# A change to a kernel

A Trainium2 kernel in raw Bass. Each change is traced through the code before it is run; then its result is given, and at the end why.

## The inputs

From the reference program:

~~~python
kernel_name = 'mk_lm_tower_d1_tok_ids256_r4_1c4cf9'
~~~

The reference program's inputs, by name, type and shape:

~~~text
x: int32 [8, 256]
L0_tok_byte_embed: float32 [64, 32]
L0_tok_channel_embed: float32 [4, 32]
L0_tok_start_token: float32 [32]
L0_tok_in_w: float32 [64, 32]
L0_tok_in_b: float32 [64]
L0_tok_conv_w: float32 [6, 64, 64, 3]
L0_tok_conv_b: float32 [6, 64]
L0_tok_pw_w: float32 [6, 64, 64]
L0_tok_pw_b: float32 [6, 64]
L0_tok_out1_w: float32 [64, 64]
L0_tok_out1_b: float32 [64]
L0_tok_out2_w: float32 [64, 64]
L0_tok_out2_b: float32 [64]
L0_attn_Q: float32 [8, 64, 64]
L0_attn_E: float32 [8, 64, 64]
L0_ffn_ln1_w: float32 [64]
L0_ffn_ln2_w: float32 [64]
L0_ffn_wq: float32 [64, 64]
L0_ffn_wk: float32 [32, 64]
L0_ffn_wv: float32 [32, 64]
L0_ffn_wo: float32 [64, 64]
L0_ffn_router_w: float32 [8, 64]
L0_ffn_w1: float32 [8, 170, 64]
L0_ffn_w2: float32 [8, 64, 170]
L0_ffn_w3: float32 [8, 170, 64]
~~~

## The kernel

This version passes the check below. Parts that the changes do not touch are left out, as marked.

~~~python
import concourse.bass as bass
from concourse import mybir
from contextlib import ExitStack
import numpy as np
B, T, C, V, EMB = 8, 256, 64, 64, 32
LAYERS, TAPS, PAD = 6, 3, 64
HEADS = 8
NH, NKV, HD = 4, 2, 16
NE, HID, MAIN = 8, 170, 128
REM = HID - MAIN
PAIRS, TILES, P = 4, 16, 128
RC = 3
CH = NE + RC
ORDER = (8, 0, 1, 2, 9, 3, 4, 5, 10, 6, 7)
PLACE = {j: i for i, j in enumerate(ORDER)}
# ... lines 16 to 19 left out
def tower(nc, x, tcn_w, tcn_b, out2_b, emb, in_b, attn_q, attn_e, qkv_w, wo_t, ln1, ln2, router,
          w1m, w1r, w3m, w3r, w2m, w2r, cos_t, sin_t, out):
    f32, f16, bf16, i32 = mybir.dt.float32, mybir.dt.float16, mybir.dt.bfloat16, mybir.dt.int32
# ... lines 23 to 27 left out
    with ctx:
# ... lines 29 to 32 left out
        banks = ctx.enter_context(nc.psum_tensor("bank", [P, 8, 512], f32))
        bank = [banks[:, i, :] for i in range(8)]
# ... lines 35 to 46 left out
        onehot = sb("onehot", [P, 4, T])
# ... lines 48 to 50 left out
        ids = idx[0:B, 0, :]
# ... lines 52 to 57 left out
        ident16 = sb("ident16", [P, P], f16)
# ... lines 59 to 65 left out
        h = sb("h", [P, TILES, V])
        cen = sb("cen", [P, 2, 4, V])
        sqr = sb("sqr", [P, 2, 4, V])
        ex = sb("ex", [P, 2, 4, V])
        stat = sb("stat", [P, 16, TILES])
        s2 = sb("s2", [P, 2, 4, V])
        shl = sb("shl", [P, 2, 4, 2, V], f16)
        qw = sb("qw", [P, 4, P])
        qwh = sb("qwh", [P, 2, 4, P], f16)
        ew = sb("ew", [P, 4, C])
        sTs = sb("sTs", [P, TILES, P], f16)
        shared = sb("shared", [P, 12288])
        sTd = shared[:, 0:2048].rearrange("p (x t) -> p x t", x=PAIRS)
# ... lines 79 to 84 stand in the diff
        hhx = shared[:, RING * 512:RING * 512 + CH * 512].bitcast(f16) \
            .rearrange("p (j w c) -> p j w c", j=CH, w=2)
        qT = sb("qT", [P, 2, 4, 512])
        oT = sb("oT", [P, 2, 4, P])
        oTx = sb("oTx", [P, 2, 2, 4, P], f16)
        ewx = sb("ewx", [P, 2, 4, C], f16)
        xf = sb("xf", [P, TILES, C])
        hx = sb("hx", [P, TILES, C])
        qkvw = sb("qkvw", [P, P])
        qkvh = sb("qkvh", [P, 2, P], f16)
        lns = sb("lns", [P, 2])
        WOH = 2 * C + 2
        NWO = 2 * WOH
# ... lines 98 to 100 left out
        hTs = sb("hTs", [P, TILES, P], f16)
# ... lines 102 to 105 left out
        selb = qst_row[0:B, 0:4 * P].rearrange("p (a c) -> p a c", c=P)
        idsb = qst_row[0:B, 4 * P:4 * P + T]
# ... lines 108 to 116 left out
        cenB = qw[:, 0:2, :].rearrange("p a (b v) -> p (a b) v", v=V)
        sqrB = sb("sqrB", [P, 4, V])
        hrB = qw[:, 2:4, :].rearrange("p a (b v) -> p (a b) v", v=V)
        shlB = sb("shlB", [P, 4, 2, V], f16)
        rw = sb("rw", [P, NE])
        rwh = sb("rwh", [P, 2, NE], f16)
        w1s = sb("w1s", [P, CH, P])
        w3s = qT[:, :, :, :].rearrange("p a b c -> p (a b c)")[:, 0:CH * P].rearrange("p (j c) -> p j c", c=P)
        w1h = sb("w1h", [P, 2, CH, P], f16)
        w3h = sb("w3h", [P, 2, CH, P], f16)
        w2h = sb("w2h", [P, 2, NE, C], f16)
        w2xh = sb("w2xh", [P, 2, NE, C], f16)
        w2in = hTs[:, :, :].rearrange("p a b -> p (a b)").bitcast(f32)
# ... lines 130 to 136 stand in the diff
        lowidx = sb("lowidx", [P, NE, NE])
        gate = sb("gate", [P, TILES, NE])
        sil = qT[:, :, 3, :]
        moe = qst[:, :, :, :, :, :].rearrange("p a b c d e -> p (a b c d e)")[:, 0:4 * 2 * NE * C].bitcast(f32) \
            .rearrange("p (k t e c) -> p k t e c", k=NE // 2, t=4, e=2)
        fin = L
        names = ["ld_tok", "ld_emb", "ld_tcn0", "ld_tcn1", "ld_lns", "ld_attn", "ld_ffn", "ld_w1", "ld_w3", "ld_w2", "stored", "wlow_ready", "high_cast", "lns_ready",
                 "gchain", "consts", "memz", "bd_zero", "vchain", "embc_ready", "table_ps", "table_ready",
                 "pads_ready", "ids_ready", "ids_ps", "selb_ready", "x0_ready", "onehot_ready", "emb_ps", "x_ready", "conv_ps", "hid_ready", "out_gelu", "pw_ps", "pw_gelu",
                 "out1_ps", "logits_ps", "logits_read", "lsub_ready", "exp_ready", "lsum_ready", "ln_ready",
                 "var_ready", "rstd_ready", "s_ready", "shl0_ready", "shl_ready", "h_ready", "tr32_ps", "tr16_ps",
                 "sTs_ready", "turned_ready", "carried_ps", "M_ps", "M_ready", "q_ps", "q_ready", "om_ps",
                 "om_ready", "seconds_ready", "o_ps", "o_ready", "o_high", "o_low", "e_ps", "h2_ready", "cen2_ready", "var2_ready", "rstd2_ready", "hr_ready", "hsplit_ready", "rq_ready", "v2_ready", "parts0_ready", "copies0_ready", "parts1_ready", "copies1_ready", "trh_ps", "hTs_ready", "qkv_ps", "rope_ready",
                 "parts2_ready", "v_ready", "split_ready", "stk_ps", "stk_ready", "p1_ps", "max_ready", "nms_ready",
                 "nmT_ps", "nmT_ready", "p2_ps", "exp2_ready", "y_ps", "yT_ready", "wo_ps", "x2_ready", "ym_ready",
# ... lines 152 to 158 stand in the diff
        STACK_B = {(1, 0): 6, (1, 1): 7, (2, 1): 8, (2, 2): 9, (3, 0): 10, (3, 1): 11, (4, 1): 12, (4, 2): 13,
                   (5, 0): 14, (5, 1): 15}
        RMS_SQUARE, RMS_ROWS = {4: 0, 5: 1, 7: 2}, {5: 0, 6: 1, 8: 2}
        GATE_STEPS = ((4, 5, 6, 7), (9, 14, 15, 18), (23, 25, 26, 29), (31, 34, 36, 37))
        ROUTE_BANK = ((1, 0), (1, 0), (2, 256), (2, 288))
        A_BANK, B_BANK, DOWN_BANK, SUM_BANK, LAST_BANK = (0, 4), (3, 5), (6, 1), 2, (0, 7)
        geP = bank[7][:, 0:256].rearrange("p (a i j) -> p a i j", a=4, j=NE)
        lP = bank[7][:, 256:288].rearrange("p (a e) -> p a e", a=4)
        sumP, recP = bank[7][:, 288:292], bank[7][:, 292:296]
        restP = bank[7][:, 296:328].rearrange("p (a e) -> p a e", a=4)
        def stack_bank(g):
            return g % 2 if g < 4 else 1
        block = ctx.enter_context(nc.Block())
        @block.sync
        def _(sp):
# ... lines 174 to 199 left out
            for wm, wr, ws, s in ((w1m, w1r, w1s, "ld_w1"), (w3m, w3r, w3s, "ld_w3")):
                for half in range(2):
                    q = slice(64 * half, 64 * half + 64)
                    sp.dma_start(ws[q, 0:NE, :], wm[:, :, :]).then_inc(S[s], 16)
                    sp.dma_start(ws[q, NE:CH - 1, 0:RC * REM],
                                 wr[:, 0:2 * RC, :].rearrange("c (k j) r -> c k (j r)", j=RC)).then_inc(S[s], 16)
                    sp.dma_start(ws[q, CH - 1, 0:2 * REM],
                                 wr[:, 2 * RC:NE, :].rearrange("c j r -> c (j r)")).then_inc(S[s], 16)
            sp.dma_start(w2s[:, :, :], w2m[:, :, :]).then_inc(S["ld_w2"], 16)
            for j in range(RC):
                sp.dma_start(w2x[REM * j:REM * j + REM, j:NE:RC, :], w2r[:, j:NE:RC, :]).then_inc(S["ld_w2"], 16)
# ... lines 211 to 229 left out
        def _(pool):
# ... lines 231 to 252 left out
            nc.gpsimd.memset(w1s[:, NE:CH, :], 0.0).then_inc(S["memz"], 1)
            nc.gpsimd.memset(w3s[:, NE:CH, :], 0.0).then_inc(S["memz"], 1)
            nc.gpsimd.memset(w2x[:, :, :], 0.0).then_inc(S["memz"], 1)
            pool.wait_ge(S["memz"], 3)
            nc.gpsimd.memset(Wb[64:P, :, 0:64], 0.0).then_inc(S["wt_zero_low"], 1)
            pool.wait_ge(S["wt_zero_low"], 1)
# ... lines 259 to 267 left out
            const(nc.gpsimd.tensor_copy(ident16[:, :], identf[:, :]))
# ... lines 269 to 288 left out
            const(nc.gpsimd.affine_select(out=lowidx[:, :, :], in_=lowidx[:, :, :], compare_op=ALU.is_gt, fill=0.0,
                                    base=0, pattern=[[1, NE], [-1, NE]], channel_multiplier=0))
            def split(dst, src, ready):
                link(nc.gpsimd.tensor_copy(dst[:, :, 0, :], src))
                nc.gpsimd.tensor_tensor(dst[:, :, 1, :], src, dst[:, :, 0, :], ALU.subtract).then_inc(S[ready], 1)
# ... lines 294 to 300 left out
            def first_split(p):
# ... lines 302 to 304 left out
                split(shl[:, p % 2, :, :, :], sd[:, p, :, 0, :], "shl_ready")
# ... lines 306 to 311 left out
                g4 = slice(4 * p, 4 * p + 4)
                pool.wait_ge(S["var2_ready"], p + 1)
                nc.gpsimd.tensor_tensor(stat[:, 13:15, g4], stat[:, 11:13, g4],
                                        neghalf[:, 0:4].unsqueeze(1).to_broadcast([P, 2, 4]), ALU.pow) \
                    .then_inc(S["rstd2_ready"], 1)
            def second_split(p):
                pool.wait_ge(S["hr_ready"], p + 1)
                if p:
                    pool.wait_ge(S["trh_ps"], p)
                split(shlB[:, :, :, :], hrB[:, :, :], "hsplit_ready")
            def third_root(p):
                inverse_root(8, 7, p, "ss_ready", "r2_ready")
            def third_split(p):
# ... lines 325 to 331 stand in the diff
                link(nc.gpsimd.tensor_tensor(m[:, :, 0:2, :], m[:, :, 0:2, :], m[:, :, 2:4, :], ALU.add))
                link(nc.gpsimd.tensor_tensor(m[:, :, 0, :], m[:, :, 0, :], m[:, :, 1, :], ALU.add))
                nc.gpsimd.tensor_tensor(x2[:, 2 * b:2 * b + 2, :], m[:, :, 0, :], xf[:, 2 * b:2 * b + 2, :],
                                        ALU.add).then_inc(S["x2_ready"], 1)
                pool.wait_ge(S["x2_ready"], b + 1)
            def both_rows(p):
                g4 = slice(4 * p, 4 * p + 4)
                nc.gpsimd.tensor_tensor(hx[:, g4, :], h[:, g4, :], x2[:, g4, :], ALU.add).then_inc(S["hx_ready"], 1)
                pool.wait_ge(S["hx_ready"], p + 1)
            def low_part(u):
                n_, i = u // CH, u % CH
                pool.wait_ge(S["hi_ready"], u + 1)
                if n_:
# ... lines 345 to 387 left out
            def pair_copies(p):
                d_ = qst[:, p % 2, :, :, :, :]
                q_, k_ = slice(0, 4), slice(4, 6)
                for i, (heads, dst, src) in enumerate(((q_, 1, 0), (q_, 2, 0), (q_, 4, 3), (k_, 3, 0), (k_, 5, 0),
# ... lines 392 to 444 left out
            for b in range(3, B):
                if b in RMS_ROWS:
                    third_split(RMS_ROWS[b])
                if b in RMS_SQUARE and b < B - 1:
                    third_root(RMS_SQUARE[b])
                head_sum(b - 1)
                if b % 2 == 0:
                    both_rows(b // 2 - 1)
            for u in range(PAIRS * CH):
                low_part(u)
                if u == 1:
                    third_root(2)
                if u == 4:
                    third_split(2)
                if u == 10:
# ... lines 460 to 466 stand in the diff
        @block.scalar
        def _(act):
            def conv_gelu(l, s):
                act.wait_ge(S["conv_ps"], 2 * l + s + 1)
                if l:
                    act.wait_ge(S["pw_ps"], 2 * (l - 1) + s + 1)
                nc.scalar.activation(hid1[:, 2 * s:2 * s + 2, :], banks[:, 2 * s:2 * s + 2, 0:T], ACT.Gelu,
                                     bias=bt[:, l:l + 1]).then_inc(S["hid_ready"], 1)
            def pw_gelu(l, s):
                act.wait_ge(S["pw_ps"], 2 * l + s + 1)
                if l:
                    act.wait_ge(S["x_ready"], 2 * (l - 1) + s + 1)
# ... lines 479 to 492 left out
            for p in range(PAIRS):
                act.wait_ge(S["emb_ps"], p + 1)
                nc.scalar.copy(Xp[:, p, PAD + 1:PAD + T], bank[p][:, 1:T]).then_inc(S["x0_ready"], 1)
            act.wait_ge(S["ld_tcn0"], 64)
            def high_parts(l):
# ... lines 498 to 503 left out
                elif l in (1, 2):
                    act.wait_ge(S["lns_ready"], 1)
                    act.wait_ge(S[("ld_w1", "ld_w3")[l - 1]], 96)
                    nc.scalar.mul((w1h, w3h)[l - 1][:, 0, :, :], (w1s, w3s)[l - 1][:, :, :], lns[:, 1:2]) \
# ... lines 508 to 512 left out
                elif l == 4:
                    act.wait_ge(S["ld_ffn"], 12 * 16)
                    nc.scalar.mul(qkvh[:, 0, :], qkvw[:, :], lns[:, 0:1]).then_inc(S["high_cast"], 1)
                    nc.scalar.mul(rwh[:, 0, :], rw[:, :], lns[:, 1:2]).then_inc(S["high_cast"], 1)
# ... lines 517 to 534 left out
            def turned_rows(p):
                act.wait_ge(S["tr32_ps"], p + 1)
                nc.scalar.copy(sTd[:, p, :], bank[0][:, :]).then_inc(S["turned_ready"], 1)
            def sixteen_turned(p):
                act.wait_ge(S["tr16_ps"], p + 1)
                nc.scalar.copy(sTs[:, 4 * p:4 * p + 4, :].rearrange("p a b -> p (a b)"),
                               bank[1][:, 0:256].bitcast(f16)).then_inc(S["sTs_ready"], 1)
            def outer_out(p):
                act.wait_ge(S["M_ps"], p + 1)
                nc.scalar.copy(Ms[:, p, :, :, :].rearrange("p b k j -> p (b k j)"), bank[1][:, 0:384]) \
                    .then_inc(S["M_ready"], 1)
            def first_seconds():
# ... lines 547 to 549 left out
                nc.scalar.copy(d_[:, :, 0:4, 3, :], t6[:, :, 0:4, :]).then_inc(S["seconds_ready"], 1)
                nc.scalar.copy(d_[:, :, 4:6, 1, :], t6[:, :, 4:6, :]).then_inc(S["seconds_ready"], 1)
            def q_out(p, a):
                act.wait_ge(S["q_ps"], 4 * p + a + 1)
                if p == 0 and a == 0:
                    act.wait_ge(S["wlow_ready"], 2)
# ... lines 556 to 559 left out
            def o_out(g):
# ... lines 561 to 569 left out
                nc.scalar.copy(oTx[:, g % 2, 0, :, :], oT[:, g % 2, :, :]).then_inc(S["o_high"], 1)
            def h_rows(p):
                act.wait_ge(S["trh_ps"], p + 1)
                nc.scalar.copy(hTs[:, 4 * p:4 * p + 4, :].rearrange("p a b -> p (a b)"),
                               bank[QKV_BANK[p]][:, 0:256].bitcast(f16)).then_inc(S["hTs_ready"], 1)
            def stacked(g):
                act.wait_ge(S["stk_ps"], g + 1)
                nc.scalar.copy(qkT[:, g, :, :].rearrange("p a b -> p (a b)"),
                               bank[stack_bank(g)][0:96, 0:384].bitcast(bf16)).then_inc(S["stk_ready"], 1)
            def first_copies():
                d_ = qst[:, 0, :, :, :, :]
                q_, k_ = slice(0, 4), slice(4, 6)
                for heads, dst, src, parts in ((q_, 1, 0, 1), (q_, 2, 0, 1), (k_, 3, 0, 1), (k_, 5, 0, 1), (q_, 4, 3, 2),
# ... lines 583 to 585 left out
                    nc.scalar.copy(d_[:, :, heads, dst, :], d_[:, :, heads, src, :]).then_inc(S["copies0_ready"], 1)
# ... lines 587 to 626 left out
                    stacked(2 * (g - TILES + 2))
                    stacked(2 * (g - TILES + 2) + 1)
                if g == 12:
                    first_seconds()
                    nc.scalar.activation(warm[:, :], vcol[:, :], ACT.Exp)
            def probs(b, u):
                act.wait_ge(S["p2_ps"], 3 * b + u + 1)
                if b >= 2:
                    act.wait_ge(S["y_ps"], b - 1)
                nc.scalar.activation(pT[:, b % 2, u, :], bank[5 + (3 * b + u) % 2][:, :],
                                     ACT.Exp).then_inc(S["exp2_ready"], 1)
            def y_rows(b):
                act.wait_ge(S["y_ps"], b + 1)
# ... lines 640 to 649 stand in the diff
                    .then_inc(S["rexp_ready"], 1)
            def router_tanh(p):
                act.wait_ge(S["rexp_in"], p + 1)
                nc.scalar.activation(lg[:, p, :, :], lg[:, p, :, :], ACT.Tanh, scale=1.0 / (16 * FFN_SCALE)) \
                    .then_inc(S["tanh_ready"], 1)
            def router_squares(p):
                act.wait_ge(S["eighth_ready"], p - 1)
                for i in range(3):
                    r = nc.scalar.activation(lg[:, p, :, :], lg[:, p, :, :], ACT.Square)
                    if i < 2:
                        r.then_inc(S["squared"], 1)
                        act.wait_ge(S["squared"], 2 * (p - 2) + i + 1)
                r.then_inc(S["rexp_ready"], 1)
            def last_pair_rows():
                act.wait_ge(S["qkv_ps"], PAIRS)
                nc.scalar.copy(rq[:, :, :].rearrange("p a c -> p (a c)"), bank[QKV_BANK[3]][:, :]) \
                    .then_inc(S["rq_ready"], 1)
            def second_copies():
                d_ = qst[:, 1, :, :, :, :]
                q_, k_ = slice(0, 4), slice(4, 6)
                for heads, dst, src, parts in ((q_, 1, 0, 1), (q_, 2, 0, 1), (k_, 3, 0, 1), (k_, 5, 0, 1), (q_, 4, 3, 3),
                                               (k_, 4, 1, 4)):
                    act.wait_ge(S["parts1_ready"], parts)
                    nc.scalar.copy(d_[:, :, heads, dst, :], d_[:, :, heads, src, :]).then_inc(S["copies1_ready"], 1)
            h_rows(2)
            second_copies()
            for b in range(B - 1):
# ... lines 677 to 680 left out
                if (b, 0) in STACK_B:
                    stacked(STACK_B[b, 0])
                if b == 6:
                    f_rows(0, 1)
                for u in range(3):
                    if u == 2 and b == 0:
                        stacked(4)
                        stacked(5)
                    if u == 2 and (b, 1) in STACK_B:
                        stacked(STACK_B[b, 1])
                    probs(b, u)
                    if u == 0 and b == 2:
# ... lines 693 to 698 stand in the diff
            probs(B - 1, 2)
            router_exp(0)
            router_exp(1)
            def high_part(u):
                n_, i = u // CH, u % CH
                act.wait_ge(S["hh_ready"], u + 1)
                if n_:
                    act.wait_ge(S["w2_ps"], 16 * (n_ - 1) + 4 * FREED[i] + 4)
                nc.scalar.copy(hhx[:, i, 0, :], hh[:, u % RING, :]).then_inc(S["hi_ready"], 1)
# ... lines 708 to 713 stand in the diff
                    router_tanh(2)
                if u == 21:
                    router_squares(2)
                if u == 23:
                    f_rows(3, SUM_BANK)
                if u == 26:
                    router_tanh(3)
                if u == 30:
                    router_squares(3)
                act.wait_ge(S["a_ps"], u + 1)
                if u >= 2:
                    act.wait_ge(S["hh_ready"], u - 1)
                nc.scalar.activation(sil[:, u % 2, :], bank[A_BANK[u % 2]][:, :], ACT.Silu,
                                     scale=1.0 / FFN_SCALE).then_inc(S["sil_ready"], 1)
# ... lines 728 to 731 left out
        def _(dve):
# ... lines 733 to 755 left out
            for p in range(PAIRS):
                dve.wait_ge(S["ids_ps"], p + 1)
                V_.tensor_scalar(onehot[:, p, 1:T], bank[6 + p // 2][:, T * (p % 2) + 1:T * (p % 2) + T], vcol[:, 0:1],
                                 None, ALU.is_equal).then_inc(S["onehot_ready"], 1)
            V_.memset(Wb[0:64, :, 64:P], 0.0).then_inc(S["wt_zero_high"], 1)
            def residual(l, s):
                dve.wait_ge(S["pw_gelu"], 2 * l + s + 1)
                dve.wait_ge(S["conv_ps"], 2 * l + s + 1)
                x_ = Xp[:, 2 * s:2 * s + 2, PAD:PAD + T]
                V_.tensor_tensor(x_, x_, hid2[:, 2 * s:2 * s + 2, :], ALU.add).then_inc(S["x_ready"], 1)
# ... lines 766 to 775 left out
            def low(hi_, lo_, src, scale):
                return V_.scalar_tensor_tensor(lo_, src, scale, hi_, ALU.mult, ALU.subtract)
# ... lines 778 to 782 left out
            def up_low(i):
                dve.wait_ge(S["lns_ready"], 1)
                dve.wait_ge(S["high_cast"], 3 + i)
                dst, src = ((w1h, w1s), (w3h, w3s))[i]
                low(dst[:, 0, :, :], dst[:, 1, :, :], src[:, :, :], lns[:, 1:2]).then_inc(S["wlow_ready"], 1)
                dve.wait_ge(S["wlow_ready"], i + 1)
            def down_low():
                for i, (dst, src) in enumerate(((w2h, w2s), (w2xh, w2x))):
# ... lines 791 to 793 left out
            def router_low():
                dve.wait_ge(S["high_cast"], 8)
                link(low(qkvh[:, 0, :], qkvh[:, 1, :], qkvw[:, :], lns[:, 0:1]))
                low(rwh[:, 0, :], rwh[:, 1, :], rw[:, :], lns[:, 1:2]).then_inc(S["wts_ready"], 1)
# ... lines 798 to 829 left out
            def centre(p, src, c_, q_, at, ready):
                g4 = slice(4 * p, 4 * p + 4)
                link(V_.tensor_reduce(stat[:, 2, g4], src, AX, ALU.add))
                link(V_.scalar_tensor_tensor(c_, bc4(stat[:, 2, g4]), -1.0 / V, src, ALU.mult, ALU.add))
                link(V_.tensor_tensor(q_, c_, c_, ALU.mult))
# ... lines 835 to 942 left out
            link(V_.tensor_copy(shl[:, 0, :, 0, :], sd[:, 0, :, 0, :]))
            V_.tensor_tensor(shl[:, 0, :, 1, :], sd[:, 0, :, 0, :], shl[:, 0, :, 0, :], ALU.subtract) \
# ... lines 945 to 989 left out
            def third_max(b, u):
                dve.wait_ge(S["p1_ps"], 3 * b + u + 1)
                g, h0, nh = (2 * b, 0, 4) if u == 0 else (2 * b + 1, 2 * (u - 1), 2)
                V_.tensor_reduce(nmx[:, g, h0:h0 + nh],
                                 bank[4 - (3 * b + u) % 2][:, :].rearrange("p (n s) -> p n s", n=nh),
                                 AX, ALU.max, negate=True).then_inc(S["max_ready"], 1)
            def max_split(b):
                dve.wait_ge(S["max_ready"], 3 * b + 3)
# ... lines 998 to 1005 left out
            def max_out(b):
# ... lines 1007 to 1009 left out
                V_.tensor_copy(nmT[:, b % 2, :, :].rearrange("p a b -> p (a b)"),
                               bank[0][:, 0:P].bitcast(bf16)).then_inc(S["nmT_ready"], 1)
            def shares(b):
# ... lines 1013 to 1015 left out
                for half, b_ in enumerate((2, 7)):
                    heads = slice(2 * half, 2 * half + 2)
                    tiles = bank[b_][:, 0:NWO].rearrange("p (a x) -> p a x", a=2)
# ... lines 1019 to 1025 left out
                dve.wait_ge(S["x2_ready"], 2 * p + 2)
                link(V_.tensor_tensor(sqr[:, 0, :, :], x2[:, g4, :], x2[:, g4, :], ALU.mult))
                link(V_.tensor_reduce(stat[:, 10, g4], sqr[:, 0, :, :], AX, ALU.add))
                V_.tensor_scalar(stat[:, 7, g4], stat[:, 10, g4], 1.0 / C, 1e-6, ALU.mult, ALU.add) \
                    .then_inc(S["ss_ready"], 1)
            def rms_rows(p):
                g4 = slice(4 * p, 4 * p + 4)
                dve.wait_ge(S["r2_ready"], p + 1)
                if p >= 2:
                    dve.wait_ge(S["fsplit_ready"], p - 1)
                V_.tensor_tensor(s2[:, p % 2, :, :], x2[:, g4, :], bc4(stat[:, 8, g4]), ALU.mult) \
                    .then_inc(S["fs_ready"], 1)
            def b8(ap):
# ... lines 1039 to 1046 stand in the diff
                l_ = lg[:, p, :, :]
                b_, c_ = ROUTE_BANK[p]
                ps = bank[b_][:, c_:c_ + 4 * NE].rearrange("p (a e) -> p a e", a=4)
                link(V_.tensor_reduce(stat[:, 10, g4], ps, AX, ALU.max))
                V_.tensor_tensor(l_, ps, b8(stat[:, 10, g4]), ALU.subtract).then_inc(S["rexp_in"], 1)
            def eighth_root(p):
                dve.wait_ge(S["tanh_ready"], p - 1)
                l_ = lg[:, p, :, :]
                link(V_.tensor_scalar(restP, l_, -1.0, 1.0, ALU.mult, ALU.add))
                link(V_.reciprocal(restP, restP))
                V_.scalar_tensor_tensor(l_, l_, 1.0, restP, ALU.add, ALU.mult).then_inc(S["eighth_ready"], 1)
            def both_ways(p):
                e_i = lg[:, p, :, :].unsqueeze(3).to_broadcast([P, 4, NE, NE])
                return lP.unsqueeze(2).to_broadcast([P, 4, NE, NE]), e_i
            def ranks(p):
                dve.wait_ge(S["rexp_ready"], p + 1)
                if p == 0:
                    dve.wait_ge(S["yT_ready"], B)
# ... lines 1065 to 1068 left out
            def ranks_even(p):
                e_j, e_i = both_ways(p)
                low = lowidx[:, :, :].unsqueeze(1).to_broadcast([P, 4, NE, NE])
# ... lines 1072 to 1103 left out
            for b in range(1, B):
                if b + 1 < B:
# ... lines 1106 to 1115 left out
                if b + 1 < B:
# ... lines 1117 to 1126 left out
            def downs(b_, tt):
                return bank[b_][:, :].rearrange("p (t e c) -> p t e c", t=4, e=2)[:, tt, :, :]
            def mix(n_, k, b_, tt=slice(0, 4)):
# ... lines 1130 to 1132 left out
                V_.tensor_tensor(moe[:, k, tt, :, :], downs(b_, tt), weights_of(n_, k, tt), ALU.mult) \
                    .then_inc(S["mix_ready"], 1)
            def weigh_odd(n_, k):
                tt, b_ = slice(0, 4), DOWN_BANK[1]
                dve.wait_ge(S["w2_ps"], 16 * n_ + 4 * k + 4)
                link(V_.tensor_tensor(downs(b_, tt), downs(b_, tt), weights_of(n_, k, tt), ALU.mult))
            def add_odd(n_, k):
                tt, b_ = slice(0, 4), DOWN_BANK[1]
                dve.wait_ge(S["mix_ready"], 2 * n_ + k // 2 + 1)
                V_.tensor_tensor(moe[:, k - 1, :, :, :], downs(b_, tt), moe[:, k - 1, :, :, :], ALU.add) \
# ... lines 1143 to 1161 left out
            def add_expert(k, e, t_, b_):
                g, n_ = TILES - 4 + t_, 2 * k + e
                return V_.scalar_tensor_tensor(fin[:, g, :], downs(b_, slice(t_, t_ + 1))[:, 0, e, :],
# ... lines 1165 to 1183 left out
            for u in range(PAIRS * CH):
# ... lines 1185 to 1187 left out
                dve.wait_ge(S["sil_ready"], u + 1)
                dve.wait_ge(S["b_ps"], u + 1)
                if u >= RING:
                    dve.wait_ge(S["lo_ready"], u - RING + 1)
                V_.scalar_tensor_tensor(hh[:, u % RING, :], bank[B_BANK[u % 2]][:, :], HH_SCALE / FFN_SCALE,
                                        sil[:, u % 2, :], ALU.mult, ALU.mult).then_inc(S["hh_ready"], 1)
                if u == 2:
                    shares(B - 1)
# ... lines 1196 to 1202 left out
                    add_odd(n_ - 1, 3)
                if n_ and i == 9:
                    result(n_ - 1)
                if i == (8 if n_ < PAIRS - 1 else 7):
                    mix(n_, 0, DOWN_BANK[0])
                if i == 10 and n_ < PAIRS - 1:
                    weigh_odd(n_, 1)
                if u == 3:
                    rms_rows(2)
                if u == 12:
                    rms_square(3)
                if u == 13:
# ... lines 1215 to 1221 stand in the diff
                if u == 28:
                    eighth_root(3)
                for p_, (first, second, third, fourth) in enumerate(GATE_STEPS):
                    if u == first:
                        ranks(p_)
                    if u == second:
                        ranks_even(p_)
                    if u == third:
                        ranks_end(p_)
                    if u == fourth:
                        gates(p_)
            last_rows_in()
# ... lines 1234 to 1237 left out
        def _(pe):
            def mm(out_, l_, r_, a, z, skip=False):
                return nc.tensor.matmul(out_, l_, r_, start=a, stop=z, skip_group_check=skip)
            pads = Xp[:, :, 0:PAD].bitcast(bf16)
            def keep_busy(n_, b_):
                for _i in range(n_):
                    mm(bank[b_][:, :].rearrange("p (a t) -> p a t", a=4), pads[:, 0, :], pads, True, True)
# ... lines 1245 to 1248 left out
            for p in range(PAIRS):
                mm(bank[6 + p // 2][:, T * (p % 2) + 1:T * (p % 2) + T], selb[:, p, :], idsb[:, 1:T], True, True) \
                    .then_inc(S["ids_ps"], 1)
            pe.wait_ge(S["embc_ready"], 1)
            mm(bank[4][:, 0:64], embc[:, :, :].rearrange("p a b -> p (a b)"), embp[:, V:2 * V], True, True)
            mm(bank[4][:, 64:65], inw2[:, :, :].rearrange("p a b -> p (a b)"), startc[:, :], True, True) \
# ... lines 1255 to 1257 left out
            for p in range(PAIRS):
                pe.wait_ge(S["onehot_ready"], p + 1)
                mm(bank[p][:, 1:T], table[:, :], onehot[:, p, 1:T], True, True).then_inc(S["emb_ps"], 1)
            lo_, hi_ = slice(0, 64), slice(64, P)
            def conv(l, s):
# ... lines 1263 to 1267 left out
                for k in range(TAPS):
                    at = PAD - (TAPS - 1 - k) * 2 ** l
                    w, a, z = (TAPS + 1) * l + k, k == 0, k == TAPS - 1
                    for rows_, b_ in ((lo_, 2 * s), (hi_, 2 * s + 1)):
                        for cols_, t_ in ((lo_, 2 * s), (hi_, 2 * s + 1)):
                            r = mm(bank[b_][cols_, 0:T], Wq[rows_, w, :], Xp[rows_, t_, at:at + T], a, z, True)
                r.then_inc(S["conv_ps"], 1)
            def pointwise(l, s):
# ... lines 1276 to 1278 left out
                for rows_, b_ in ((lo_, 4 + 2 * s), (hi_, 5 + 2 * s)):
                    for cols_, t_ in ((lo_, 2 * s), (hi_, 2 * s + 1)):
                        r = mm(bank[b_][cols_, 0:T], Wq[rows_, (TAPS + 1) * l + TAPS, :], hid1[rows_, t_, :], True, True, True)
                r.then_inc(S["pw_ps"], 1)
            def out1(p):
                pe.wait_ge(S["x_ready"], 2 * (LAYERS - 1) + p + 1)
                if p == 0:
                    pe.wait_ge(S["wt_zero_low"], 1)
                    pe.wait_ge(S["wt_zero_high"], 1)
                mm(bank[p][:, 0:T], Wb[:, 0, :], Xp[:, p, PAD:PAD + T], True, True) \
                    .then_inc(S["out1_ps"], 1)
            def logits(p):
                pe.wait_ge(S["out_gelu"], p + 1)
                for tt in range(2):
                    r = mm(bank[4 + p][:, P * tt:P * tt + P], hid1[:, p, P * tt:P * tt + P], Wb[:, 1, :],
# ... lines 1294 to 1317 left out
            def prep(p):
# ... lines 1319 to 1331 left out
                for a in range(4):
                    r = nc.tensor.transpose(bank[1][:, 64 * a:64 * a + 64].bitcast(f16),
                                            shl[:, p % 2, a, :, :].rearrange("p a b -> p (a b)"), ident16[:, :])
                r.then_inc(S["tr16_ps"], 1)
            def outer_sums(p):
# ... lines 1337 to 1341 left out
                for hf in range(2):
                    for k in range(3):
                        c0 = 64 * (3 * hf + k)
                        parts = [(2 * hf, 64 if k == 0 else P)] + ([(2 * hf + 1, 64)] if k == 2 else [])
                        prods = [(a, rows, x_, w_) for a, rows in parts for x_, w_ in ((0, 0), (0, 1), (1, 0))]
                        for i, (a, rows, x_, w_) in enumerate(prods):
                            for cols_ in (lo_, hi_):
                                r = mm(bank[1][cols_, c0:c0 + 64], shl[0:rows, p % 2, a, x_, :],
                                       shl[0:rows, p % 2, a, w_, :], i == 0, i == len(prods) - 1, True)
                r.then_inc(S["M_ps"], 1)
            def query(p, a):
# ... lines 1353 to 1370 left out
                rhs = sTs[:, 4 * p:4 * p + 4, :].rearrange("p a b -> p (a b)")
                for w in range(2):
                    r = mm(bank[QUERY_BANK[p][a]][:, :], qwh[:, w, a, :], rhs, w == 0, w == 1)
                r.then_inc(S["q_ps"], 1)
            def omega(g):
# ... lines 1376 to 1382 left out
                for x, rows_ in enumerate((lo_, hi_)):
                    for cc, cols_ in enumerate((lo_, hi_)):
                        t0 = P * (g % 4) + 64 * cc
                        r = mm(bank[4 + x][cols_, 0:256].rearrange("p (j t) -> p j t", j=4),
                               sTd[rows_, p, t0:t0 + 64], qT[rows_, p % 2, :, t0:t0 + 64], True, True, True)
                r.then_inc(S["om_ps"], 1)
            def carried(g, phase):
# ... lines 1390 to 1398 left out
                for x, rows_ in enumerate((lo_, hi_)):
# ... lines 1400 to 1406 left out
                    for h2, cols_ in enumerate((lo_, hi_)):
                        o = bank[6 + cc][cols_, P * x:P * x + P].rearrange("p (a t) -> p a t", a=2)
                        r = mm(o, Ms[rows_, p, (g // 2) % 2, k - 1, :], q_[:, :, h2, :], first, False, True)
                        if phase == 0:
                            r.then_inc(S["carried_ps"], 1)
            def attend(g):
# ... lines 1413 to 1415 left out
                for cc, rows_ in enumerate((lo_, hi_)):
                    o_ = om[rows_, g % 2, :].rearrange("p (a h t) -> p a h t", h=2, t=64)
                    for h2, cols_ in enumerate((lo_, hi_)):
                        r = mm(bank[6 + cc][cols_, 0:256].rearrange("p (a t) -> p a t", a=4), sd[rows_, p, g % 4, 0, :],
                               o_[:, :, h2, :], 2 * (g % 2) + cc == 0, True, True)
                r.then_inc(S["o_ps"], 1)
            def project(g):
# ... lines 1423 to 1427 left out
                for a in range(4):
                    for n, (x_, w_) in enumerate(((0, 0), (0, 1), (1, 0))):
                        r = mm(bank[2][:, 64 * (g % 4):64 * (g % 4) + 64], oTx[:, g % 2, x_, a, :], ewx[:, w_, a, :],
                               a == 0 and n == 0, a == 3 and n == 2)
                r.then_inc(S["e_ps"], 1)
            def rows(p):
# ... lines 1434 to 1436 left out
                b_ = bank[QKV_BANK[p]]
                for a in range(4):
                    r = nc.tensor.transpose(b_[:, 64 * a:64 * a + 64].bitcast(f16),
                                            shlB[:, a, :, :].rearrange("p a b -> p (a b)"), ident16[:, :])
                r.then_inc(S["trh_ps"], 1)
            def qkv(p):
# ... lines 1443 to 1445 left out
                for a in range(4):
                    for w in range(2):
                        r = mm(bank[QKV_BANK[p]][:, P * a:P * a + P], hTs[:, 4 * p + a, :], qkvh[:, w, :],
# ... lines 1449 to 1471 left out
            def scores_for_max(b, u):
# ... lines 1473 to 1479 left out
                if U >= 2:
                    pe.wait_ge(S["max_ready"], U - 1)
                o = bank[4 - U % 2]
                if u == 0:
                    mm(o[:, :], identb[:, :], mask_t[:, :, :].rearrange("p a b -> p (a b)"), True, False)
                    for n_ in range(NH):
                        r = mm(o[:, P * n_:P * n_ + P], qkT[:, 2 * b, n_, :], qkT[:, 2 * b, NH + n_ // 2, :],
                               False, n_ == NH - 1)
                else:
                    for i in range(2):
                        n_ = 2 * (u - 1) + i
                        mm(o[:, T * i:T * i + T].rearrange("p (a s) -> p a s", a=2),
                           qkT[:, 2 * b + 1, n_, :], qkT[:, 2 * b:2 * b + 2, NH + n_ // 2, :], True, False)
                        r = mm(o[:, T * i + P:T * i + T], identb[:, :], mask_t[:, 0, :], False, True)
                r.then_inc(S["p1_ps"], 1)
            def max_rows(b):
                pe.wait_ge(S["nms_ready"], b + 1)
                if b:
                    pe.wait_ge(S["nmT_ready"], b)
# ... lines 1499 to 1504 left out
            def scores_shifted(b, u):
                pe.wait_ge(S["nmT_ready"], b + 1)
# ... lines 1507 to 1511 left out
                if U >= 2:
                    pe.wait_ge(S["exp2_ready"], U - 1)
                o = bank[5 + U % 2]
                if u < 2:
                    for i in range(2):
                        n_ = 2 * u + i
                        ov_ = o[:, T * i:T * i + T].rearrange("p (a s) -> p a s", a=2)
                        mm(ov_, qkT[:, 2 * b, NH + n_ // 2, :], qkT[:, 2 * b:2 * b + 2, n_, :], True, False)
                        mm(ov_, selh[:, n_, :], nmT[:, b % 2, :, :], False, False)
                        r = mm(o[:, T * i:T * i + P], identb[:, :], mask_s[:, 0, :], False, True)
                else:
                    mm(o[:, :], identb[:, :], mask_s[:, :, :].rearrange("p a b -> p (a b)"), True, False)
                    for n_ in range(NH):
                        ov_ = o[:, P * n_:P * n_ + P]
                        mm(ov_, selh[:, n_, :], nmT[:, b % 2, 1, :], False, False)
                        r = mm(ov_, qkT[:, 2 * b + 1, NH + n_ // 2, :], qkT[:, 2 * b + 1, n_, :],
                               False, n_ == NH - 1)
                r.then_inc(S["p2_ps"], 1)
            def values(b):
                pe.wait_ge(S["exp2_ready"], 3 * b + 3)
# ... lines 1532 to 1540 left out
                for n_ in range(NH):
                    o = bank[7][32 * n_:32 * n_ + 32, 0:T]
                    c0 = T * (n_ % 2)
                    mm(o, vaug[:, 2 * b, n_ // 2, :], pT[:, b % 2, n_ // 2, c0:c0 + T], True, False)
                    r = mm(bank[7][32 * n_:32 * n_ + 32, P:T], vaug[:, 2 * b + 1, n_ // 2, :],
                           pT[:, b % 2, 2, P * n_:P * n_ + P], False, True)
                r.then_inc(S["y_ps"], 1)
            def out_rows(b):
                pe.wait_ge(S["yT_ready"], b + 1)
                if b:
                    pe.wait_ge(S["ym_ready"], 2 * b)
                else:
                    pe.wait_ge(S["h2_ready"], PAIRS)
                    pe.wait_ge(S["ld_ffn"], 12 * 16)
                for a in range(2):
                    for rows_, c0, b_ in ((lo_, 0, 2), (hi_, WOH, 7)):
                        r = mm(bank[b_][:, WOH * a:WOH * a + WOH], yT[rows_, b % 2, P * a:P * a + P],
# ... lines 1558 to 1564 stand in the diff
                    pe.wait_ge(S["rexp_in"], 1)
                elif p == 2:
                    pe.wait_ge(S["ym_ready"], TILES)
# ... lines 1568 to 1584 stand in the diff
            prep(0)
            pe.wait_ge(S["out_gelu"], PAIRS)
            keep_busy(3, 3)
            query(0, 0)
            query(0, 1)
            query(0, 2)
            query(0, 3)
            outer_sums(0)
            omega(0)
            pe.wait_ge(S["ld_attn"], 80)
            for g in range(TILES):
                p, s = g // 4, g % 4
                if g == 2:
# ... lines 1598 to 1647 left out
            for b in range(1, B - 1):
# ... lines 1649 to 1669 left out
            scores_shifted(B - 1, 0)
            f_transposed(1, 1)
            values(B - 2)
            scores_shifted(B - 1, 1)
            scores_shifted(B - 1, 2)
            out_rows(B - 2)
            routed(1, 1)
            def down(n_, k, t_):
# ... lines 1678 to 1683 left out
                if v == 0:
                    pe.wait_ge(S["exp2_ready"], 3 * B)
# ... lines 1686 to 1688 left out
                b_ = bank[DOWN_BANK[k % 2]]
# ... lines 1690 to 1693 left out
                for j, es in groups.items():
                    o = b_[:, P * t_ + C * (es[0] % 2):P * t_ + C * (es[-1] % 2) + C]
                    for n, (x_, w_) in enumerate(parts):
                        mm(o, hhx[:, PLACE[NE + j], x_, c],
                           w2xh[:, w_, es[0]:es[-1] + 1, :].rearrange("p e c -> p (e c)"), n == 0, False)
                    for e in es:
                        o = b_[:, P * t_ + C * (e % 2):P * t_ + C * (e % 2) + C]
                        for n, (x_, w_) in enumerate(parts):
                            r = mm(o, hhx[:, PLACE[e], x_, c], w2h[:, w_, e, :], False, e == es[-1] and n == 2)
                r.then_inc(S["w2_ps"], 1)
            def last_high():
                pe.wait_ge(S["hi_ready"], PAIRS * CH)
                pe.wait_ge(S["sil_ready"], PAIRS * CH)
                pe.wait_ge(S["gate_ready"], PAIRS)
                for t_ in range(4):
                    c, o = slice(P * t_, P * t_ + P), bank[LAST_BANK[t_ // 2]][:, P * t_:P * t_ + P]
                    for w_ in range(2):
                        mm(o, hhx[:, PLACE[NE + 2], 0, c], w2xh[:, w_, NE - 2:NE, :].rearrange("p e c -> p (e c)"),
                           t_ % 2 == 0 and w_ == 0, False)
                        for e in range(2):
                            mm(o[:, C * e:C * e + C], hhx[:, PLACE[NE - 2 + e], 0, c], w2h[:, w_, NE - 2 + e, :], False,
                               False)
            def last_low(t_):
                pe.wait_ge(S["lo_ready"], PAIRS * CH)
                c, o = slice(P * t_, P * t_ + P), bank[LAST_BANK[t_ // 2]][:, P * t_:P * t_ + P]
                mm(o, hhx[:, PLACE[NE + 2], 1, c], w2xh[:, 0, NE - 2:NE, :].rearrange("p e c -> p (e c)"), False, False)
                for e in range(2):
                    r = mm(o[:, C * e:C * e + C], hhx[:, PLACE[NE - 2 + e], 1, c], w2h[:, 0, NE - 2 + e, :], False,
                           t_ % 2 == 1 and e == 1)
                r.then_inc(S["w2_ps"], 1)
            def sum_up(n_, k):
                if n_ < 2 and k == 0:
                    pe.wait_ge(S["rexp_in"], 3 + n_)
                if n_ and k == 0:
                    pe.wait_ge(S["fin_ready"], 2 * n_)
                pe.wait_ge(S["added"], 2 * n_ + k // 2 + 1)
                for e in range(2):
                    r = mm(bank[SUM_BANK][:, 0:4 * C].rearrange("p (t c) -> p t c", c=C), identf[:, :],
                           moe[:, k, :, e, :],
                           k == 0 and e == 0, k == 2 and e == 1)
# ... lines 1734 to 1753 stand in the diff
                    out_rows(B - 1)
                if u == 10:
                    f_transposed(2, SUM_BANK)
                if u == 12:
                    routed(2, SUM_BANK)
                if u == 22:
                    f_transposed(3, SUM_BANK)
                if u == 24:
                    routed(3, SUM_BANK)
                if n_ and i in (0, 1):
                    down(n_ - 1, 2, 2 * i)
                    down(n_ - 1, 2, 2 * i + 1)
# ... lines 1766 to 1792 left out
def kernel(**inputs):
# ... lines 1794 to 1833 left out
    args.append(nc.dram_tensor("out_0_dram", (B, T, C), _mybir.dt.float32, kind="ExternalOutput").ap())
# ... lines 1835 to 1837 left out
~~~

## The check

Each version is built for the chip and then run in the instruction-level simulator with its race detector on. The run must end, and the outputs must be finite and agree with the reference within bounds. A version can fail by a data race, a semaphore race, a deadlock, NaN or inf, wrong values, a read of memory that it has not written, or a refusal by the build. The simulator fills memory that was never written with NaN and refuses most reads of bytes that still belong to an earlier tile.

## Change 1, to the kernel above

~~~diff
--- before.py
+++ after.py
@@ -79,6 +79,7 @@
         Ms = shared[:, 2048:3584].rearrange("p (x b k u) -> p x b k u", x=PAIRS, k=3, u=C)
         sd = shared[:, 3584:5632].rearrange("p (x a d v) -> p x a d v", x=PAIRS, a=4, d=2)
         om = shared[:, 11264:12288].rearrange("p (a c) -> p a c", a=2)
+        shf = shared[:, 9216:10240].bitcast(f16).rearrange("p (x a w c) -> p x a w c", x=2, a=4, w=4)
         rq = shared[:, 8704:9216].rearrange("p (a c) -> p a c", c=P)
         RING = 6
         hh = shared[:, 0:RING * 512].rearrange("p (j c) -> p j c", j=RING)
@@ -130,7 +131,9 @@
         w2s = w2in[:, 0:NE * C].rearrange("p (e c) -> p e c", c=C)
         w2x = w2in[:, NE * C:2 * NE * C].rearrange("p (e c) -> p e c", c=C)
         x2 = idx[:, :, :].rearrange("p a b -> p (a b)").bitcast(f32).rearrange("p (g c) -> p g c", c=C)
-        fTs = onehot[:, :, :].rearrange("p a b -> p (a b)").bitcast(f16).rearrange("p (g c) -> p g c", c=P)
+        fT2a = onehot[:, :, :].rearrange("p a b -> p (a b)").bitcast(f16).rearrange("p (a x t) -> p a x t", a=2, x=2)
+        fT2b = sTs[:, :, :].rearrange("p g t -> p (g t)").rearrange("p (a x t) -> p a x t", a=2, x=2)
+        fT2 = [fT2a[:, 0], fT2a[:, 1], fT2b[:, 0], fT2b[:, 1]]
         lg = sb("lg", [P, 4, 4, NE])
         ge = sqr[:, 0, :, :].rearrange("p a (i j) -> p a i j", j=NE)
         gt = sqr[:, 1, :, :].rearrange("p a (i j) -> p a i j", j=NE)
@@ -152,7 +155,7 @@
                  "ss_ready", "r2_ready", "fs_ready", "fsplit_ready", "trf_ps", "fTs_ready", "rt_ps", "rexp_in",
                  "rexp_ready", "tanh_ready", "eighth_ready", "squared", "gate_ready", "a_ps", "b_ps", "sil_ready", "hh_ready", "w2_ps", "mix_ready",
                  "sum_ps", "added", "odd_mixed", "last_acc", "last_odd", "fin_ready", "wts_ready", "w1cast", "w2_scaled", "w2_cast", "hx_ready", "hi_ready", "lo_ready",
-                 "wt_zero_low", "wt_zero_high"]
+                 "wt_zero_low", "wt_zero_high", "f_twice"]
         S = {n: sem(n) for n in names}
         QKV_BANK = (3, 3, 7, 1)
         QUERY_BANK = ((2, 3, 2, 3), (3, 0, 1, 3), (3, 0, 3, 0), (0, 1, 0, 1))
@@ -325,7 +328,7 @@
                 pool.wait_ge(S["fs_ready"], p + 1)
                 if p >= 2:
                     pool.wait_ge(S["trf_ps"], p - 1)
-                split(shl[:, p % 2, :, :, :], s2[:, p % 2, :, :], "fsplit_ready")
+                split(shf[:, p % 2, :, 1:3, :], s2[:, p % 2, :, :], "fsplit_ready")
             def head_sum(b):
                 pool.wait_ge(S["ym_ready"], 2 * b + 2)
                 m = ym[:, b % 2, :, :, :]
@@ -460,7 +463,7 @@
                     head_sum(B - 1)
                 if u == 13:
                     third_root(3)
-                if u == 20:
+                if u == 17:
                     third_split(3)
                 if u == 24:
                     both_rows(3)
@@ -640,10 +643,14 @@
                 if b >= 2:
                     act.wait_ge(S["wo_ps"], b - 1)
                 nc.scalar.copy(yT[:, b % 2, :], bank[7][:, 0:T]).then_inc(S["yT_ready"], 1)
+            def f_twice(p):
+                act.wait_ge(S["fsplit_ready"], p + 1)
+                nc.scalar.copy(shf[:, p % 2, :, 0:4:3, :], shf[:, p % 2, :, 1:3, :]) \
+                    .then_inc(S["f_twice"], 1)
             def f_rows(p, b_):
                 act.wait_ge(S["trf_ps"], p + 1)
-                nc.scalar.copy(fTs[:, 4 * p:4 * p + 4, :].rearrange("p a b -> p (a b)"),
-                               bank[b_][:, 0:256].bitcast(f16)).then_inc(S["fTs_ready"], 1)
+                nc.scalar.copy(fT2[p].rearrange("p x t -> p (x t)"), bank[b_][:, :].bitcast(f16)) \
+                    .then_inc(S["fTs_ready"], 1)
             def router_exp(p):
                 act.wait_ge(S["rexp_in"], p + 1)
                 nc.scalar.activation(lg[:, p, :, :], lg[:, p, :, :], ACT.Exp, scale=1.0 / FFN_SCALE) \
@@ -693,6 +700,8 @@
                         last_pair_rows()
                 if (b, 2) in STACK_B:
                     stacked(STACK_B[b, 2])
+                if b >= 5:
+                    f_twice(b - 5)
             probs(B - 1, 0)
             y_rows(B - 2)
             probs(B - 1, 1)
@@ -708,6 +717,10 @@
             for u in range(PAIRS * CH):
                 if u == 1:
                     y_rows(B - 1)
+                if u == 8:
+                    f_twice(2)
+                if u == 20:
+                    f_twice(3)
                 if u == 11:
                     f_rows(2, SUM_BANK)
                 if u == 14:
@@ -1039,8 +1052,8 @@
                 return ap.unsqueeze(2).to_broadcast([P, 4, NE])
             def router_rows(p, b_):
                 dve.wait_ge(S["trf_ps"], p + 1)
-                V_.tensor_copy(fTs[:, 4 * p:4 * p + 4, :].rearrange("p a b -> p (a b)"),
-                               bank[b_][:, 0:256].bitcast(f16)).then_inc(S["fTs_ready"], 1)
+                V_.tensor_copy(fT2[p].rearrange("p x t -> p (x t)"), bank[b_][:, :].bitcast(f16)) \
+                    .then_inc(S["fTs_ready"], 1)
             def router_in(p):
                 g4 = slice(4 * p, 4 * p + 4)
                 dve.wait_ge(S["rt_ps"], p + 1)
@@ -1215,7 +1228,7 @@
                     router_in(2)
                 if u == 19:
                     eighth_root(2)
-                if u == 20:
+                if u == 17:
                     rms_rows(3)
                 if u == 24:
                     router_in(3)
@@ -1558,7 +1571,7 @@
                                wo_sb[rows_, c0:c0 + WOH], True, True)
                 r.then_inc(S["wo_ps"], 1)
             def f_transposed(p, b_):
-                pe.wait_ge(S["fsplit_ready"], p + 1)
+                pe.wait_ge(S["f_twice"], p + 1)
                 if p == 0:
                     pe.wait_ge(S["stk_ready"], TILES)
                 elif p == 1:
@@ -1568,17 +1581,19 @@
                 else:
                     pe.wait_ge(S["rexp_in"], 3)
                     pe.wait_ge(S["fin_ready"], 2)
-                for a in range(4):
-                    r = nc.tensor.transpose(bank[b_][:, 64 * a:64 * a + 64].bitcast(f16),
-                                            shl[:, p % 2, a, :, :].rearrange("p a b -> p (a b)"), ident16[:, :])
+                for x_ in range(2):
+                    for a in range(4):
+                        r = nc.tensor.transpose(bank[b_][:, 256 * x_ + 64 * a:256 * x_ + 64 * a + 64].bitcast(f16),
+                                                shf[:, p % 2, a, 2 * x_:2 * x_ + 2, :].rearrange("p a b -> p (a b)"),
+                                                ident16[:, :])
                 r.then_inc(S["trf_ps"], 1)
             def routed(p, b_):
                 pe.wait_ge(S["fTs_ready"], p + 1)
                 c_ = ROUTE_BANK[p][1]
                 for a in range(4):
-                    for w in range(2):
-                        r = mm(bank[b_][:, c_ + NE * a:c_ + NE * a + NE], fTs[:, 4 * p + a, :], rwh[:, w, :], w == 0,
-                               w == 1)
+                    for i, (x_, w) in enumerate(((0, 0), (0, 1), (1, 0), (1, 1))):
+                        r = mm(bank[b_][:, c_ + NE * a:c_ + NE * a + NE], fT2[p][0:64, x_, P * a:P * a + P],
+                               rwh[0:64, w, :], i == 0, i == 3)
                 r.then_inc(S["rt_ps"], 1)
             pe.wait_ge(S["out_gelu"], 2)
             keep_busy(9, 1)
@@ -1734,20 +1749,26 @@
                 r.then_inc(S["sum_ps"], 1)
             for u in range(PAIRS * CH):
                 n_, i = u // CH, u % CH
-                rhs = fTs[:, 4 * n_:4 * n_ + 4, :].rearrange("p a b -> p (a b)")
                 if i == 0:
                     pe.wait_ge(S["fTs_ready"], n_ + 1)
-                for w_, banks_, read, done in ((w1h, A_BANK, "sil_ready", "a_ps"), (w3h, B_BANK, "hh_ready", "b_ps")):
-                    if u == 0:
-                        pe.wait_ge(S["wlow_ready"], 2)
-                        pe.wait_ge(S["nmT_ready" if w_ is w1h else "max_ready"], B if w_ is w1h else 3 * B)
-                    if u == 1 and w_ is w3h:
-                        pe.wait_ge(S["exp2_ready"], 3 * B - 1)
-                    if u >= 2:
-                        pe.wait_ge(S[read], u - 1)
-                    for w in range(2):
-                        r = mm(bank[banks_[u % 2]][:, :], w_[:, w, ORDER[i], :], rhs, w == 0, w == 1)
-                    r.then_inc(S[done], 1)
+                a_, b_ = bank[A_BANK[u % 2]][:, :], bank[B_BANK[u % 2]][:, :]
+                if u == 0:
+                    pe.wait_ge(S["wlow_ready"], 2)
+                    pe.wait_ge(S["nmT_ready"], B)
+                if u >= 2:
+                    pe.wait_ge(S["sil_ready"], u - 1)
+                mm(a_, w1h[lo_, 0, ORDER[i], :], fT2[n_][lo_, 0, :], True, False)
+                if u == 0:
+                    pe.wait_ge(S["max_ready"], 3 * B)
+                if u == 1:
+                    pe.wait_ge(S["exp2_ready"], 3 * B - 1)
+                if u >= 2:
+                    pe.wait_ge(S["hh_ready"], u - 1)
+                mm(b_, w3h[hi_, 0, ORDER[i], :], fT2[n_][hi_, 0, :], True, False)
+                mm(a_, w1h[lo_, 1, ORDER[i], :], fT2[n_][lo_, 0, :], False, False)
+                mm(b_, w3h[hi_, 1, ORDER[i], :], fT2[n_][hi_, 0, :], False, False)
+                mm(a_, w1h[lo_, 0, ORDER[i], :], fT2[n_][lo_, 1, :], False, True).then_inc(S["a_ps"], 1)
+                mm(b_, w3h[hi_, 0, ORDER[i], :], fT2[n_][hi_, 1, :], False, True).then_inc(S["b_ps"], 1)
                 if u == 0:
                     values(B - 1)
                 if u == 1:
~~~

### Trace

1. The hunks, in order.
 - `shf` is new: f32 columns 9216:10240 of `shared`, seen as f16 `[P,2,4,4,64]`.
 - `fTs` becomes `fT2`: pairs 0 and 1 in `onehot`, pairs 2 and 3 in `sTs`.
 - There is a new semaphore `f_twice`.
 - Pool `third_split` targets `shf[..., 1:3, :]`. Its call for pair 3 moves from u 20 to 17.
 - ACT gains `f_twice(p)`, and `f_rows` copies a whole bank. `f_twice` is called at b 5 and 6 and at u 8 and 20.
 - DVE `router_rows` copies a whole bank, and `rms_rows(3)` moves from u 20 to 17.
 - PE `f_transposed` makes eight transposes, `routed` four products on rows 0:64, and the up projections three products each on half the rows.

2. Shapes. `shf`: 1024 f32 are 2048 f16, and 2·4·4·64 = 2048. `onehot` has 4·256 f32 = 2048 f16 = 2·2·512. `sTs` has 16·128 = 2048 f16. Each `fT2[p]` is `[P,2,512]`, which flattens to 1024. `bank[b_][:, :].bitcast(f16)` is 1024 columns too. No allocation grows.

3. Does `shf` overlap live data? `hh` is 0:3072 and `hhx` is 3072:8704 (11·512 beyond 3072). `rq` is 8704:9216 and `om` is 11264:12288. `sd` ends at 5632. The range 9216:10240 touches none of these. Any view made in an omitted line cannot be examined.

4. What do the slots hold? `split` writes slot 1 with the f16 high part and slot 2 with the rest. `f_twice` reads 1:3 and writes `0:4:3`, which is slots 0 and 3. The result is high, high, low, low, with all four written. Transposing `2*x_:2*x_+2` gives x=0 with the high part in rows 0:64 and in rows 64:128, and x=1 with the low part in both. Output column 256·x+64·a in f32 is 512·x+128·a in f16, which is what `fT2[p][.., x_, P*a:..]` reads.

5. Values of the up projections. `w1s` and `w3s` are loaded into both halves by `q = slice(64 * half, ...)`, so rows lo and hi hold the same weights. `a_` gets wh·fh + wl·fh + wh·fl, on lo rows; `b_` the same on hi rows. Only wl·fl is dropped, about 2^-22 of the product, a negligible loss. `routed` keeps all four terms on rows 0:64. The numbers agree.

6. Row tiles. lo and hi matmuls may run at once in the array. The Trainium skill's PSUM page makes two row tiles in one bank a collision. Here `a_` uses banks 0/4 only from lo, and `b_` uses 3/5 only from hi. At u=0 the pair is 0 and 3, at u=1 it is 4 and 5. They never share a bank. Each bank's group begins with `True` and ends with `True`, and because the two open groups are in different banks, they do not clear each other's bits.

7. The waits of the removed loop. Bank 0 at u=0 still has `nmT_ready` B. Bank 3 has `max_ready` 3B before the first `b_`, and this also covers bank 4 at u=1. Bank 5 at u=1 has `exp2_ready` 3B−1 = 23, the completion of U=22, its last reader. For u≥2, `sil_ready` u−1 precedes `a_` and `hh_ready` u−1 precedes `b_`. At u=2 the latter is the read of unit 0. `wlow_ready` 2 remains first. Could waiting for `hh_ready` with `a_` open lock? Unit u−2 needs only its own `a_ps` and `b_ps`, already issued. It closes.

8. Whole-bank transposes. Bank 1, pair 0: `stk_ready` TILES covers the stacks. Columns 384:512 were last printed in use by the last QKV rows, whose copy comes before the last stacks can be built. Pair 1 waits `rexp_in` 1, the read of route columns 0:32. Bank 2, pair 2: `out_rows` used columns 0:260, and `ym_ready` TILES covers their reading. Pair 3 overwrites 256:288, which holds pair 2's routes: `rexp_in` 3 is the increment after `router_in(2)` has read them. `fin_ready` 2 covers the sums of n=0. `sum_up(1, 0)` waits `rexp_in` 4, after pair 3 is routed and read. No bank content is lost.

9. Reuse of `shf` and the order of its writers. For p=2, Pool waits `trf_ps` 1, and that transpose waited `f_twice` 1, so both ACT's read and PE's read of half 0 are over. `f_twice(2)` waits `fsplit_ready` 3, which carries the same order. For p=3 it is `trf_ps` 2. PE waits `f_twice` p+1, which itself follows Pool's increment, so slots 1 and 2 are covered as well.

10. Deadlock with ACT in the attention loop. `f_twice(0)` ends b=5 and `f_rows(0, 1)` comes in b=6, in the right order. `f_twice(1)` ends b=6, before `probs(7,0)` and `y_rows(6)`. It needs Pool's `third_split(1)` at b=6, `r2_ready` 2 from b=5, and DVE's `rms_rows(1)`. `x2_ready` 4 comes from `head_sum(3)` at Pool b=4. None needs `y_rows(6)`. PE before `f_transposed(1, 1)` runs `scores_shifted(7,0)`, whose U=21 waits `exp2_ready` 20, met by `probs(6,1)`. PE's place for `f_transposed(0, ...)`, and DVE's for `rms_rows(0)` and `(1)`, are left out. For pair 0 the transpose needs `stk_ready` 16, reached at ACT b=5, u=2, shortly before `f_twice(0)`. No printed line puts it ahead of `scores_shifted(5,2)`.

11. Deadlock in the FFN loop, pair 2. ACT at u=8 waits for Pool's `third_split(2)` at u=4, which needs `hi_ready` 5 and DVE's `rms_rows(2)` at u=3. DVE needs `sil_ready` 4, already issued by ACT. PE at u=10 waits `f_twice` 3, and ACT's `f_rows(2)` is at u=11. No cycle.

12. Pair 3. ACT at u=20 needs `third_split(3)` at Pool u=17, hence `hi_ready` 18. The call of `high_part` in ACT's loop is left out; a lag of one or two units satisfies this. DVE's `rms_rows(3)` at u=17 needs `r2_ready` 4, from Pool u=13 after DVE's `rms_square(3)` at u=12, which needs `x2_ready` 8 from Pool u=10. All are earlier units. Moving both sides from 20 to 17 is what lets ACT wait at 20. PE transposes at 22 and ACT copies at 23. In order.

13. `fT2[2]` and `fT2[3]` over `sTs`. Its printed readers are the `query` products. `f_rows(2)` follows them through the whole attention chain (`q_ps`, `h2_ready`, scores). `onehot` was already overwritten for this purpose, and its readers ended in the embedding.

14. Operand legality. Transpose input and output are f16, the ACT copy has three free dimensions, and operands start at partition 0 or 64 on both sides of each product. The step slice `0:4:3` counts 2. `routed` on rows 0:64 shares its bank only with work ordered by `fTs_ready` and `rexp_in`.

15. Weighing. No printed line yields a fault. The riskiest new access is the whole-bank transpose of pair 3 over the route columns of pair 2, closed by `pe.wait_ge(S["rexp_in"], 3)`. Next is ACT's wait at u=20, closed by `third_split(3)` at u=17. The remaining doubt is in omitted lines: other views of `shared` and the PE order around b=5. The forecast is a pass.

Verdict before the run: it passes the check (chance of passing: 82 in 100).

### Result

The version passed the check. It also gave the right result on a Trainium2 chip.

## Why change 1 passed

A near version deadlocked:

~~~text
DeadlockException: Deadlock detected!
simulate(): machine quiescent with 9 timeline(s) still parked — deadlock:
  Core 0: ACT waits for PL, PL waits for ACT.
  Core 0: ACT is stuck at I-1204 (TensorCopy, kernel.py:648): fsplit_ready (Sem201) is 3 and must be >= 4. PL I-537 (TensorTensor, kernel.py:296) would add 1, but comes 4 instructions after I-530, where PL is stuck.
  Core 0: PL is stuck at I-530 (EventSemaphore, just before kernel.py:349): hi_ready (Sem228) is 20 and must be >= 21. ACT I-1216 (TensorCopy, kernel.py:716) would add 1, but comes 7 instructions after I-1204, where ACT is stuck; 23 more instructions would add to it.
[cut]
~~~

From that version to this one:

~~~diff
--- before.py
+++ after.py
@@ -464,5 +464,5 @@
                 if u == 13:
                     third_root(3)
-                if u == 20:
+                if u == 17:
                     third_split(3)
                 if u == 24:
@@ -718,7 +718,7 @@
                 if u == 1:
                     y_rows(B - 1)
-                if u == 6:
+                if u == 8:
                     f_twice(2)
-                if u == 21:
+                if u == 20:
                     f_twice(3)
                 if u == 11:
@@ -1229,5 +1229,5 @@
                 if u == 19:
                     eighth_root(2)
-                if u == 20:
+                if u == 17:
                     rms_rows(3)
                 if u == 24:
~~~

The tightest place is ACT's wait for pair 3. `f_twice(3)` waits `fsplit_ready` 4 at the top of ACT's u 20, and ACT issues nothing later until it passes. Pool must therefore reach `third_split(3)` on increments that ACT has already issued.

The near version shows the limit. ACT stood in `f_twice(3)` at `if u == 21:`, with `fsplit_ready` 3 of 4. Pool stood at I-530, where `low_part(20)` waits `hi_ready` 21 and found 20. Its `third_split(3)` came after that, under `if u == 20:`. The missing increment was ACT's I-1216, seven instructions behind I-1204, so each engine waited for the other.

The message puts `hi_ready` at 20, which is u−1, at the top of ACT's u 21. By the same lag it is 19 at u 20. `if u == 17:` in Pool needs only 18, one to spare.

DVE's `rms_rows(3)` had to move too. At u 20 it would follow a wait for `sil_ready` 21, which ACT issues only after `f_twice(3)` in its u 20. At u 17 it needs 18 (this mix: not run).

The rule is from the code and the message: a wait on an in-order queue must be met by work that depends on nothing behind it.

The trace in hindsight. The forecast was right. Step 12 decided it: it counted `hi_ready` 18 for Pool's u 17 against ACT's wait at u 20, and saw why Pool and DVE moved together. It assumed "a lag of one or two units" because the call of `high_part` is left out. The near run fits that: 20 at the top of u 21.

Step 7 is false in "Unit u−2 needs only its own `a_ps` and `b_ps`". From unit 6 on, DVE also waits `lo_ready`, which is u−7 for unit u−2 (13 at u=20), so Pool and ACT's `high_part` are in the chain. That wait closes by step 12's order.

Steps 3, 10 and 13 rested partly on left-out lines. The pass settles for this program step 15's doubts, other views of `shared` and the PE order around b=5.

To carry over. When a new cross-engine wait is put into an in-order engine's software-pipelined loop, count which of that engine's own increments the producer needs before it signals, and check that all were issued before the wait, with the loop's lag included.
